# A change to a kernel

A Trainium2 kernel in raw Bass. Each change is traced through the code before it is run; then its result is given, and at the end why.

## The inputs

From the reference program:

~~~python
kernel_name = 'mk_gps_d2_gnn_r8_f0ffe3'
~~~

The reference program's inputs, by name, type and shape:

~~~text
x: float32 [3125, 512]
src: int32 [53125]
dst: int32 [53125]
edge_attr_32: float32 [53125, 32]
edge_attr_4: float32 [53125, 4]
L0_gnn_Wk: float32 [512, 512]
L0_gnn_bk: float32 [512]
L0_gnn_Wq: float32 [512, 512]
L0_gnn_bq: float32 [512]
L0_gnn_Wv: float32 [512, 512]
L0_gnn_bv: float32 [512]
L0_gnn_Wff: float32 [512, 512]
L0_gnn_bff: float32 [512]
L0_mix_qkv_w: float32 [1536, 512]
L0_mix_qkv_b: float32 [1536]
L0_mix_out_w: float32 [512, 512]
L0_mix_out_b: float32 [512]
L0_mix_ln_gamma: float32 [512]
L0_mix_ln_beta: float32 [512]
L0_ffn_Wg: float32 [512, 8]
L0_ffn_bg: float32 [8]
L0_ffn_W1: float32 [8, 512, 256]
L0_ffn_b1: float32 [8, 256]
L0_ffn_W2: float32 [8, 256, 512]
L0_ffn_b2: float32 [8, 512]
L1_gnn_W_pre0: float32 [128, 128]
L1_gnn_b_pre0: float32 [128]
L1_gnn_W_pre1: float32 [128, 128]
L1_gnn_W_nd0: float32 [128, 128]
L1_gnn_b_nd0: float32 [128]
L1_gnn_W_nd1: float32 [128, 128]
L1_gnn_W_g1: float32 [256, 256]
L1_gnn_b_g1: float32 [256]
L1_gnn_W_g2: float32 [256, 256]
L1_gnn_b_g2: float32 [256]
L1_gnn_W_f1: float32 [32, 32]
L1_gnn_W_f2: float32 [32, 512]
L1_gnn_W_s1: float32 [384, 32]
L1_gnn_W_s2: float32 [32, 512]
L1_gnn_W_o0: float32 [128, 128]
L1_gnn_b_o0: float32 [128]
L1_gnn_W_o1: float32 [128, 128]
L1_mix_W_qkv: float32 [1536, 512]
L1_mix_W_proj: float32 [512, 512]
L1_mix_b_proj: float32 [512]
L1_ffn_Wg: float32 [512, 16]
L1_ffn_bg: float32 [16]
L1_ffn_We: float32 [16, 512, 512]
L1_ffn_be: float32 [16, 512]
~~~

## The kernel

This version passes the check below. Parts that the changes do not touch are left out, as marked.

~~~python
from contextlib import ExitStack
import concourse.bass as bass
from concourse import mybir
F32 = mybir.dt.float32
I32 = mybir.dt.int32
BF16 = mybir.dt.bfloat16
F16 = mybir.dt.float16
ALU = mybir.AluOpType
ACT = mybir.ActivationFunctionType
AX = mybir.AxisListType.X
RMAX = bass.bass_isa.ReduceOp.max
P = 128
N = 3125
D = 512
NT = -(-N // P)
NP = NT * P
E = 53125
EU = 16
ET = -(-E // (P * EU)) * EU
# ... lines 20 to 31 left out
XO = -(-XS // 4) * 4
HID = 32
STATS = 7
ST = (ET * P + NT * (P - 1)) // P
SB = 20
SN = ST // SB
SQ = SB // 4
SS = SB // 2
EP = -(-ST // EU)
# ... lines 41 to 48 left out
def need(eng, sem, value):
    if isinstance(value, int) and value <= 0:
        return
    eng.wait_ge(sem, value)
# ... lines 53 to 60 left out
class Stage:
# ... lines 62 to 71 left out
    def sb(self, name, shape, dt=F32):
        return self.ctx.enter_context(self.nc.sbuf_tensor(f"{self.name}_{name}", shape, dt))
    def ps(self, name, shape, dt=F32):
        return self.ctx.enter_context(self.nc.psum_tensor(f"{self.name}_{name}", shape, dt))
# ... lines 76 to 90 left out
def norm_factors(vec, s_step, at, keep, tmp, eps=1e-5):
# ... lines 92 to 102 left out
def put_chunk(pool, io, keep, rec, s_rec, s_put, first, i, count):
    def load(j):
        need(pool, s_put[j % 3], 16 * PUT * (j // 3))
        cols = slice(PUT * (first + j), PUT * (first + j + 1))
# ... lines 107 to 112 left out
    for k in range(PUT):
        col = PUT * (first + i) + k
        pool.indirect_dma_start(
            io["slots1"], bass.IndirectOffsetOnAxis(ap=keep.row1[:, col:col + 1], axis=0), rec[:, i % 3, k, :], None,
# ... lines 117 to 120 left out
def load_consts(nc, io, keep):
    with Stage(nc, "consts") as s:
        tmp = s.sb("tmp", [P, 2, NT])
        s_c, s_st, s_v, s_r = (s.sem(n) for n in ("consts", "stats", "steps", "powers"))
        s_x = [s.sem(f"x{b}") for b in range(NB)]
        with nc.Block() as block:
# ... lines 127 to 130 left out
                xv = io["x"].rearrange("(t p) f -> p t f", p=P)
                for b in range(NB):
                    sp.dma_start(keep.X[:, U * b:U * (b + 1), :], xv[:, U * b:U * (b + 1), :]).then_inc(s_x[b], 16)
                sp.wait_ge(s_c, 32)
            @block.vector
            def _(vec):
                for n in range(NT):
# ... lines 138 to 143 stand in the diff
                vec.tensor_scalar(tmp[:, 1, :], keep.rstd[:], 1e-5, None, ALU.subtract).then_inc(s_v, 1)
                vec.wait_ge(s_r, 1)
                vec.reciprocal(keep.rstd[:], keep.rstd[:]).then_inc(s_v, 1)
                vec.wait_ge(s_v, at + 2)
                vec.tensor_tensor(tmp[:, 1, :], tmp[:, 1, :], keep.rstd[:], ALU.mult).then_inc(s_v, 1)
                vec.wait_ge(s_v, at + 3)
                vec.tensor_tensor(tmp[:, 1, :], tmp[:, 1, :], keep.rstd[:], ALU.mult).then_inc(s_v, 1)
# ... lines 151 to 160 left out
def sort_keys(vec, s_k, s_key, s_cnt, sort):
# ... lines 162 to 202 left out
        at = 14 + 3 * c
# ... lines 204 to 210 left out
    def rows():
        at = 14 + 3 * SORT_C
        vec.wait_ge(s_k, at)
        vec.tensor_copy(sort.hi[:], sort.pos[:]).then_inc(s_k, 1)
        vec.wait_ge(s_k, at + 1)
        vec.tensor_scalar(sort.lane[:], sort.hi[:], P - 1, None, ALU.bitwise_and).then_inc(s_k, 1)
        vec.tensor_scalar(sort.hi[:], sort.hi[:], -P, None, ALU.bitwise_and).then_inc(s_k, 1)
        vec.wait_ge(s_k, at + 3)
        vec.tensor_scalar(sort.pos[:], sort.lane[:], float(ST), None, ALU.mult).then_inc(s_k, 1)
        vec.wait_ge(s_k, at + 4)
        vec.scalar_tensor_tensor(sort.row[:], sort.hi[:], 1.0 / P, sort.pos[:], ALU.mult, ALU.add).then_inc(s_k, 1)
    def owners():
        at = 14 + 3 * SORT_C + 5
        vec.wait_ge(s_k, at)
        vec.tensor_scalar(sort.start[:], sort.start[:], 1.0 / P, None, ALU.mult).then_inc(s_k, 1)
        vec.wait_ge(s_k, at + 1)
        span = [1, ST, NT]
        vec.tensor_tensor(sort.reached[0:1], sort.tiles[0:1].unsqueeze(2).broadcast_to(span),
                          sort.start[0:1].unsqueeze(1).broadcast_to(span), ALU.is_ge).then_inc(s_k, 1)
        vec.wait_ge(s_k, at + 2)
        vec.tensor_reduce(sort.owner[0:1], sort.reached[0:1], AX, ALU.add).then_inc(s_k, 1)
        vec.wait_ge(s_k, at + 3)
        vec.tensor_scalar(sort.owner_of[0:1], sort.owner[0:1], -1.0, None, ALU.add).then_inc(s_k, 1)
    return member, rank, totals, bases, place, rows, owners
def front0(nc, io, keep):
    with Stage(nc, "f0") as s:
# ... lines 237 to 243 left out
        rows, xin = s.sb("rows", [P, 3, D]), s.sb("xin", [P, 2, D])
        y, e, v = s.sb("y", [P, 2, D]), s.sb("e", [P, 2, D]), s.sb("v", [P, D])
        loc_l = s.sb("loc_l", [ST // 4, 4, P], BF16)
# ... lines 247 to 252 left out
        sort.loads, sort.owner_of = 48, keep.owner
# ... lines 254 to 256 left out
        sort1.member, sort1.rank, sort1.work, sort1.tiles, sort1.owner, sort1.reached = (
            sort.member, sort.rank, sort.work, sort.tiles, sort.owner, sort.reached)
# ... lines 259 to 262 left out
        acc = [s.ps(f"acc{k}", [P, D]) for k in range(3)]
        pkv, pks, pcnt = s.ps("pkv", [P, D]), s.ps("pks", [P, D]), s.ps("pcnt", [P, D])
        s_w, s_wm = [s.sem(f"weights{k}") for k in range(3)], [s.sem(f"mixer_weights{k}") for k in range(3)]
# ... lines 266 to 274 left out
        s_slot, s_loc, s_turn, s_line_out, s_q_in, s_loc_l = (s.sem(n) for n in (
# ... lines 276 to 281 left out
        with nc.Block() as block:
            @block.sync
            def _(sp):
# ... lines 285 to 298 left out
                def tables(i):
                    for j in range(U):
# ... lines 301 to 303 left out
                        for w in range(3):
                            sp.wait_ge(s_rows, 3 * n + w + 1)
                            sp.dma_start(io["att_rows"][w][bass.ds(n * P, P), :], rows[:, w, :]).then_inc(s_store[w], 16)
                passes(sp, NB, tables)
                for w in range(3):
                    sp.wait_ge(s_mm, 3 * (NT - 1) + w + 1)
                    sp.dma_start(W[:, :, D * w:D * (w + 1)],
                                 io["w_mix0"][:, D * w:D * (w + 1)].rearrange("(c p) n -> p c n", p=P)).then_inc(s_wm[w], 16)
# ... lines 312 to 321 left out
                def queries(i):
                    rows = io["att_rows"][0].rearrange("(t p) f -> p t f", p=P)[:, U * i:U * (i + 1), :]
                    sp.dma_start(keep.Q[:, U * i:U * (i + 1), :], rows).then_inc(s_q_in, 16)
# ... lines 325 to 342 left out
            def _(pool):
# ... lines 344 to 347 left out
                def body(b):
                    for h in range(2):
                        need(pool, s_put[h], 16 * EH * b)
                        pool.tensor_copy(row_now[:, h, :], sort.row[:, bass.ds(EU * b + EH * h, EH)])
                        pool.tensor_copy(rec_now[:, h, :, :], sort.rec[:, bass.ds(EU * b + EH * h, EH), :]).then_inc(s_now, 1)
# ... lines 353 to 360 left out
            def _(vec):
# ... lines 362 to 366 left out
                def norms(n):
                    need(vec, s_tp, 2 * n)
                    need(vec, s_res, n)
                    vec.tensor_scalar(xn[:], keep.X[:, n, :], keep.mean[:, bass.ds(n, 1)],
                                      keep.rstd[:, bass.ds(n, 1)], ALU.subtract, ALU.mult).then_inc(s_xn, 1)
                    vec.wait_ge(s_xn, n + 1)
                    vec.tensor_scalar(xh[:], xn[:], keep.rstd2[:, bass.ds(n, 1)], None, ALU.mult).then_inc(s_xh, 1)
                    vec.tensor_tensor(keep.X[:, n, :], keep.X[:, n, :], xn[:], ALU.add).then_inc(s_res, 1)
                def order(n, steps):
                    member, rank, totals, bases, place, placed, owners = steps
# ... lines 377 to 393 left out
                def tables(i):
                    for j in range(U):
# ... lines 396 to 404 left out
                        for w in range(3):
                            vec.wait_ge(s_mm, 3 * n + w + 1)
                            need(vec, s_store[w], 16 * n)
                            vec.tensor_tensor(rows[:, w, :], acc[w][:], bias[:, w, :], ALU.add).then_inc(s_rows, 1)
# ... lines 409 to 411 left out
                def mix_sums(b):
# ... lines 413 to 419 left out
                    vec.tensor_tensor(y[:, 1, :], acc[1][:], bkv[:, 0, :], ALU.add).then_inc(s_y, 1)
                def mix_values(b):
                    vec.wait_ge(s_mix, 3 * b + 3)
                    vec.tensor_tensor(v[:], acc[2][:], bkv[:, 1, :], ALU.add).then_inc(s_v, 1)
# ... lines 424 to 446 left out
                vec.tensor_copy(keep.loc[:], keep.slot[:, :, 1]).then_inc(s_loc, 1)
                vec.wait_ge(s_loc, 1)
            @block.scalar
            def _(act):
                act.wait_ge(s_gb, 32)
                def tables(i):
                    for j in range(U):
# ... lines 454 to 456 left out
                        act.activation(xnT[:, (0, 1, 0, 1, 2)[j], :], tpn[:], ACT.Copy).then_inc(s_xT, 1)
# ... lines 458 to 480 left out
                act.activation(loc_l[:], tph[0:ST // 4, :].rearrange("c (k p) -> c k p", k=4), ACT.Copy).then_inc(s_loc_l, 1)
            @block.tensor
            def _(pe):
# ... lines 484 to 527 left out
                def queries(b, k, i):
                    pe.wait_ge(s_x[k], 16 * (i + 1))
                    if isinstance(b, int) and b == 0:
                        pe.wait_ge(s_wm[0], 16)
# ... lines 532 to 537 left out
                def row_product(b, k, w, s_read, count):
                    need(pe, s_read, count)
                    if isinstance(b, int) and b == 0:
                        pe.wait_ge(s_wm[w], 16)
# ... lines 542 to 569 left out
                pe.wait_ge(s_loc, 1)
# ... lines 571 to 573 left out
def owned(nc, engine, keep, b):
    regs = []
    for j in range(SQ):
        _, four = nc.values_load_multi_w_load_instructions(
            keep.owner[0:1, bass.ds(SB * b + 4 * j, 4)], engines=[engine], min_val=0, max_val=NT - 1,
            skip_runtime_bounds_check_because="each owner counts the starts of 25 blocks that a tile has reached, less one, and the first starts at 0")
        regs.extend(four)
    return regs
def scores0(nc, io, keep):
    with Stage(nc, "s0") as s:
# ... lines 584 to 586 left out
        away, same = s.sb("away", [P, 2, D]), s.sb("same", [P, SQ, D])
# ... lines 588 to 595 left out
        s_bc, s_away, s_same, s_mm, s_prod, s_att = (s.sem(n) for n in (
            "destinations", "distances", "same", "expanded", "edge_products", "scores"))
        with nc.Block() as block:
            @block.sync
            def _(sp):
                sp.dma_start(neg[:], io["neg"][:, :]).then_inc(s_neg, 16)
                lines = io["loc_l"].rearrange("(q a) p -> q (a p)", a=4)
                def body(b):
                    for j in range(SQ):
                        need(sp, s_bc, SQ * (b - 1) + j + 1)
                        sp.dma_start(line[:, j, :], lines[bass.ds(SQ * b + j, 1), :]).then_inc(s_line[j], 16)
# ... lines 607 to 622 left out
            def _(vec):
                vec.memset(ones1[:], 1.0).then_inc(s_const, 1)
                def product(b, k):
# ... lines 626 to 628 left out
                    vec.tensor_tensor(krow[:, k % SS, :], pq[k % 5][:], krow[:, k % SS, :], ALU.mult).then_inc(s_prod, 1)
# ... lines 630 to 665 left out
            def _(pe):
# ... lines 667 to 681 left out
                def body(b):
                    node = owned(nc, mybir.EngineType.PE, keep, b)
# ... lines 684 to 715 left out
def messages0(nc, io, keep):
    with Stage(nc, "m0") as s:
# ... lines 718 to 720 left out
        away, same = s.sb("away", [P, 2, 4, P]), s.sb("same", [P, SQ, 4, P])
        pm = [s.ps(f"pm{k}", [P, 2 * D]) for k in range(4)]
# ... lines 723 to 726 left out
        s_away, s_same, s_msg, s_mm, s_add = (s.sem(n) for n in ("distances", "same", "messages", "products", "added"))
        with nc.Block() as block:
# ... lines 729 to 746 left out
            def _(vec):
                vec.memset(keep.acc[:], 0.0).then_inc(s_clear, 1)
                vec.wait_ge(s_clear, 1)
                def message(b, k):
                    t = SB * b + k
                    vec.wait_ge(s_g[k % SS], 16 * (2 * b + k // SS + 1))
                    rows = by_head(vrow[:, k % SS, :])
                    weights = keep.att[:, bass.ds(t, 1), :].rearrange("p t h -> p (t h)")
                    vec.tensor_tensor(rows, rows, over_head(weights), ALU.mult).then_inc(s_msg, 1)
                def add(t, k, node):
                    vec.wait_ge(s_mm, t + 1)
                    need(vec, s_add, t)
                    vec.tensor_tensor(keep.acc[:, node, :], keep.acc[:, node, :], pm[k % 4][:, 0:ACCW], ALU.add).then_inc(s_add, 1)
                message(0, 0)
                message(0, 1)
                def body(b):
                    node = owned(nc, mybir.EngineType.DVE, keep, b)
# ... lines 764 to 817 left out
def merge0(nc, io, keep):
    with Stage(nc, "g0") as s:
# ... lines 820 to 827 left out
        s_st, s_sm, s_agg, s_o, s_po, s_ta, s_to, s_aT, s_oT, s_mm, s_x = (s.sem(n) for n in (
# ... lines 829 to 876 left out
                def add(i, j):
                    n = U * i + j
                    vec.wait_ge(s_mm, n + 1)
                    vec.wait_ge(s_res, n + 1)
                    vec.tensor_tensor(keep.X[:, n, :], keep.X[:, n, :], pout[j % 2][:], ALU.add).then_inc(s_x, 1)
                    vec.wait_ge(s_x, n + 1)
                    vec.bn_stats(keep.stats[:, n, :], keep.X[:, n, :])
# ... lines 884 to 963 left out
def gates0(nc, io, keep):
    with Stage(nc, "r0") as s:
        RING, HOT = 2 * U, 4
# ... lines 967 to 981 left out
        padded, rows = s.sb("padded", [P, NX0], I32), s.sb("rows", [P, 2, NT], I32)
        pos, row, tile = (s.sb(n, [P, 2, NT]) for n in ("pos", "row", "tile"))
        reached, owner = s.sb("reached", [1, XO, NX0]), s.sb("owner", [1, XO])
# ... lines 985 to 994 left out
        s_row = [s.sem(f"row_out{k}") for k in range(RING)]
        s_rec, s_put = ([s.sem(f"{n}{r}") for r in range(3)] for n in ("records_in", "records_put"))
        with nc.Block() as block:
# ... lines 998 to 1130 left out
            def _(act):
                act.wait_ge(s_w, 48)
                for i in range(NB):
                    for j in range(U):
                        act.wait_ge(s_tp, U * i + j + 1)
                        need(act, s_l, 2 * (i - 1))
                        act.activation(xT[:, i % 2, :, P * j:P * (j + 1)], tp[j][:].rearrange("p (c n) -> p c n", c=KC),
                                       ACT.Copy).then_inc(s_xT, 1)
# ... lines 1139 to 1177 left out
def expert_regs(nc, engine, keep, n):
    _, four = nc.values_load_multi_w_load_instructions(
        keep.expert_of[0:1, n:n + 4], engines=[engine], min_val=0, max_val=NX0 - 1,
        skip_runtime_bounds_check_because="each owner counts the starts of 8 experts that a tile has reached, less one, and the first starts at 0")
    return four
def experts0(nc, io, keep):
    with Stage(nc, "e0") as s:
# ... lines 1185 to 1189 left out
        tp, py = ([s.ps(f"{n}{k}", [P, D]) for k in range(2)] for n in ("tp", "py"))
        ph, tg = ([s.ps(f"{n}{k}", [P, D]) for k in range(2)] for n in ("ph", "tg"))
        s_x, s_out, s_back = ([s.sem(f"{n}{k}") for k in range(r)] for n, r in (("gathered", RX), ("row_out", RY), ("row_back", RG)))
        s_tp, s_xT, s_h, s_pre, s_hid, s_tg, s_hT, s_mm, s_y, s_a0, s_a1 = (s.sem(n) for n in (
            "transposed", "xT", "hidden", "biased", "gelus", "gelusT", "hT", "products", "rows", "first_added", "second_added"))
        with nc.Block() as block:
# ... lines 1196 to 1219 left out
            def _(vec):
                expert = []
                def first(n):
                    if n % 4 == 0:
                        expert.extend(expert_regs(nc, mybir.EngineType.DVE, keep, n))
                    vec.wait_ge(s_h, n + 1)
# ... lines 1226 to 1236 left out
                def add(n, k):
                    q = 2 * n + k
                    vec.wait_ge(s_back[q % RG], 16 * (q // RG + 1))
                    if k == 1:
                        vec.wait_ge(s_a0, n + 1)
                    vec.scalar_tensor_tensor(keep.X[:, n, :], back[:, q % RG, :], keep.gates[:, k, n:n + 1], keep.X[:, n, :],
                                             ALU.mult, ALU.add).then_inc(s_a1 if k else s_a0, 1)
# ... lines 1244 to 1252 left out
            def _(act):
                def turned(n):
                    act.wait_ge(s_tp, n + 1)
                    need(act, s_h, n - 1)
                    act.activation(xT[:, n % 2, :], tp[n % 2][:], ACT.Copy).then_inc(s_xT, 1)
                def gelu(n):
                    act.wait_ge(s_pre, n + 1)
                    need(act, s_tg, n - 1)
                    act.activation(hid[:, n % 2, :], pre[:, n % 2, :], ACT.Gelu_apprx_tanh).then_inc(s_hid, 1)
                def hiddenT(n):
                    act.wait_ge(s_tg, n + 1)
                    need(act, s_mm, n - 1)
                    act.activation(hT[:, n % 2, :], tg[n % 2][:, 0:QF], ACT.Copy).then_inc(s_hT, 1)
# ... lines 1266 to 1274 left out
            def _(pe):
# ... lines 1276 to 1283 left out
                def hidden(n):
# ... lines 1285 to 1291 left out
                    ins.then_inc(s_h, 1)
                def turn_hidden(n):
                    pe.wait_ge(s_hid, n + 1)
# ... lines 1295 to 1316 left out
def tables1(nc, io, keep):
    with Stage(nc, "t1") as s:
# ... lines 1319 to 1335 left out
        s_sq, s_n1, s_g1, s_g1T, s_g2, s_g2T, s_x1, s_nd, s_row = (s.sem(n) for n in (
# ... lines 1337 to 1341 left out
        with nc.Block() as block:
            @block.sync
            def _(sp):
# ... lines 1345 to 1351 left out
                def body(i):
# ... lines 1353 to 1356 left out
                    sp.dma_start(by_d[:, bass.ds(U * i, U), :], drow[:]).then_inc(s_rout, 16)
                    sp.wait_ge(s_prow, U * (i + 1))
                    sp.wait_ge(s_row, U * (i + 1))
                    sp.dma_start(by_s[:, bass.ds(U * i, U), :], srow[:]).then_inc(s_rout, 16)
# ... lines 1361 to 1372 left out
            def _(vec):
                def body(i):
                    for j in range(U):
# ... lines 1376 to 1378 left out
                        vec.tensor_scalar(xn[:, j, :], keep.X[:, n, :], keep.mean[:, bass.ds(n, 1)],
                                          keep.rstd[:, bass.ds(n, 1)], ALU.subtract, ALU.mult).then_inc(s_xn, 1)
# ... lines 1381 to 1397 left out
                    for j in range(U):
                        vec.wait_ge(s_nd, U * i + j + 1)
                        vec.tensor_tensor(srow[:, j, 3 * P:4 * P], pr[j % 2][:, 0:P], b_nd0[:], ALU.add)
                        vec.tensor_copy(srow[:, j, 4 * P:SW], pr[j % 2][:, P:D]).then_inc(s_row, 1)
                passes(vec, NB, body)
            @block.scalar
            def _(act):
# ... lines 1405 to 1409 left out
                def body(i):
                    need(act, s_xout, 16 * U * i)
                    need(act, s_x1, i)
                    for j in range(U):
                        n = U * i + j
                        act.wait_ge(s_tp, n + 1)
                        act.activation(xT[:, :, P * j:P * (j + 1)], tp[j % 2][:].rearrange("p (c n) -> p c n", c=KC),
                                       ACT.Copy).then_inc(s_xT, 1)
# ... lines 1418 to 1423 left out
                    for j in range(U):
                        act.wait_ge(s_pr, U * i + j + 1)
                        act.activation(drow[:, j, :], pr[j % 2][:, 0:DW], ACT.Copy).then_inc(s_drow, 1)
# ... lines 1427 to 1438 left out
            def _(pe):
                def body(i):
# ... lines 1441 to 1479 left out
                    for j in range(U):
                        n = U * i + j
                        if j >= 2:
                            pe.wait_ge(s_row, n - 1)
# ... lines 1484 to 1489 left out
def mixer1(nc, io, keep):
    with Stage(nc, "x1") as s:
        BANKS = 5
# ... lines 1493 to 1497 left out
        acc = [s.ps(f"acc{k}", [P, D]) for k in range(BANKS)]
# ... lines 1499 to 1503 left out
        s_mm, s_q, s_k, s_v, s_kv, s_end = (s.sem(n) for n in ("products", "queries", "keys", "values", "kv", "blocks"))
        rec = s.sb("rec", [P, 3, PUT, RW])
        s_rec, s_put = ([s.sem(f"{n}{r}") for r in range(3)] for n in ("records_in", "records_put"))
        with nc.Block() as block:
# ... lines 1508 to 1533 left out
            def _(vec):
                vec.memset(ones[:], 1.0).then_inc(s_const, 1)
                vec.memset(zeros[:], 0.0).then_inc(s_const, 1)
                def body(i):
                    for j in range(U):
# ... lines 1539 to 1542 left out
                        vec.tensor_scalar(q[:, j, :], acc[3 * j % BANKS][:], 0.0, DH ** -0.5, ALU.max, ALU.add).then_inc(s_q, 1)
                        vec.wait_ge(s_mm, 3 * n + 2)
                        need(vec, s_kv, n - U + 1)
                        ins = vec.tensor_scalar(k_[:, j, :], acc[(3 * j + 1) % BANKS][:], 0.0, DH ** -0.5, ALU.max, ALU.add)
# ... lines 1547 to 1555 left out
                vec.memset(keep.acc[:], 0.0)
# ... lines 1557 to 1564 left out
            def _(act):
# ... lines 1566 to 1568 left out
                def body(i):
                    for j in range(U):
# ... lines 1571 to 1573 left out
                        act.activation(v[:, j, :], acc[(3 * j + 2) % BANKS][:], ACT.Copy).then_inc(s_v, 1)
# ... lines 1575 to 1580 left out
            def _(pe):
# ... lines 1582 to 1584 left out
                def products(i, j):
                    n = U * i + j
                    pe.wait_ge(s_x[j], 16 * (i + 1))
                    for w in range(3):
# ... lines 1589 to 1593 left out
                        for f in range(KC):
                            for c in range(KC) if w == 0 or f == 0 else ():
                                if w == 0:
                                    ins = pe.matmul(acc[b][:, P * f:P * (f + 1)], W[:, c, P * f:P * (f + 1)],
                                                    xT[:, j, P * c:P * (c + 1)], start=c == 0, stop=c == KC - 1)
                                else:
                                    ins = pe.matmul(acc[b][:], xT[:, j, P * c:P * (c + 1)], W[:, c, D * w:D * (w + 1)],
# ... lines 1601 to 1613 left out
                def body(i):
                    for j in range(U):
                        n = U * i + j
                        products(i, j)
                        if not (isinstance(n, int) and n == 0):
                            sums(i, (j - 1) % U, n - 1)
                passes(pe, NB, body)
# ... lines 1621 to 1629 stand in the diff
        rec = s.sb("rec", [P, EU // B, B, RW])
        tag, loc = s.sb("tag", [P, 2, B], I32), s.sb("loc", [P, 2, B])
        srow, drow = s.sb("srow", [P, S, SW]), s.sb("drow", [P, SD, DW])
        ipT, attrT = s.sb("ipT", [P, BW]), s.sb("attrT", [HID, BW])
        soft, hid = s.sb("soft", [2 * HID, BW]), s.sb("hid", [2 * HID, 2, BW])
# ... lines 1635 to 1651 stand in the diff
            if isinstance(b, int) and not 0 <= EU * b + k < ST:
                return None
            return b + k // EU, k % EU
        def steps(b):
            return range(ST - EU * b) if isinstance(b, int) and b == EP - 1 else range(EU)
        def bodies(eng, body):
            body(0)
            with eng.Fori(1, EP - 2) as b:
                body(b)
            body(EP - 2)
            body(EP - 1)
        with nc.Block() as block:
            @block.sync
            def _(sp):
                sp.dma_start(numbers[:], io["numbers"][:, :]).then_inc(s_num, 16)
                records = io["slots1"].rearrange("(p t) k -> p t k", p=P)
                def body(b):
                    for k in steps(b):
                        if k % B == 0:
                            need(sp, s_msg, EU * (b - 1) + k + B)
                            sp.dma_start(rec[:, k // B], records[:, bass.ds(EU * b + k, B), :]).then_inc(s_rec[k // B], 16)
                bodies(sp, body)
            @block.gpsimd
            def _(pool):
                def gather(b, k):
                    t = EU * b + k
                    if k % B == 0:
                        pool.wait_ge(s_rec[k // B], 16 * (b + 1))
                    need(pool, s_msg, t - S + 1)
                    need(pool, s_h, 4 * b + k // B - 1)
                    pool.sem_inc(s_go, 1)
                    for n, row, table in ((1, drow[:, k % SD, :], io["drow"]), (0, srow[:, k % S, :], io["srow"])):
                        pool.indirect_dma_start(
# ... lines 1685 to 1713 stand in the diff
                vec.tensor_scalar(w_c[:], w_c[:], 1.0 / 3.0, None, ALU.mult).then_inc(s_pre, 1)
                w_dot = w_2[HID:2 * HID, 0:P]
                vec.tensor_scalar(w_dot, w_dot, 3.0 ** -0.5, None, ALU.mult).then_inc(s_pre, 1)
                vec.wait_ge(s_pre, 2)
                vec.wait_ge(s_num, 16)
                st = Steps(vec, s_st, DV)
                def pair(b, k):
                    vec.wait_ge(s_g[k], 32 * (b + 1))
                    vectors = drow[:, k % SD, 0:3 * P]
                    vec.tensor_tensor(vectors, vectors, srow[:, k % S, 0:3 * P], ALU.mult).then_inc(s_prod, 1)
                def hidden(b, k):
                    q = 4 * b + k // B
                    vec.wait_ge(s_soft, 3 * (q + 1))
                    need(vec, s_wm, B * (q - 1))
                    vec.scalar_tensor_tensor(hid[:, k // B % 2, :], ph[:], 0.0, soft[:], ALU.max, ALU.add).then_inc(s_hid, 1)
                def equals(b, k):
# ... lines 1730 to 1732 left out
                    need(vec, s_same, q - 1)
                    vec.tensor_scalar(tag[:, par, :], rec[:, k // B, :, 2].bitcast(I32), FAR + P - 1, None, ALU.bitwise_and).then_inc(s_loc, 1)
                    vec.wait_ge(s_loc, 2 * q + 1)
                    vec.tensor_copy(loc[:, par, :], tag[:, par, :]).then_inc(s_loc, 1)
                    vec.wait_ge(s_loc, 2 * q + 2)
                    need(vec, s_seg, B * (q - 1))
                    vec.tensor_tensor(same[:, par], numbers[:].unsqueeze(1).broadcast_to([P, B, P]),
                                      loc[:, par, :].unsqueeze(2).broadcast_to([P, B, P]), ALU.is_equal).then_inc(s_same, 1)
                def message(b, k):
                    t, par = EU * b + k, k % 2
                    st.begin(t)
                    ws, msgs, x = w[:, par, :], msg[:, par, :], xs[:, par, :]
                    x0 = srow[:, k % S, 3 * P:4 * P]
                    def three(x):
                        return x.rearrange("p (c u) -> p c u", c=3)
                    vec.wait_ge(s_xs, t + 1)
                    st.did(vec.tensor_tensor(x[:, 0:P], xd[:, par, 0:P], xd[:, par, P:2 * P], ALU.add))
                    vec.wait_ge(s_wf, t + 1)
                    vec.tensor_tensor(ws, pws[par][:], ws, ALU.mult).then_inc(s_w2, 1)
                    st.wait()
                    st.did(vec.tensor_tensor(x[:, 0:P], x[:, 0:P], xd[:, par, 2 * P:3 * P], ALU.add))
                    vec.wait_ge(s_w2, t + 1)
                    need(vec, s_seg, t - 1)
                    st.did(vec.tensor_tensor(x0w[:, par, :], x0, ws[:, 3 * P:D], ALU.mult))
                    st.did(vec.tensor_tensor(three(msgs[:, 2 * P:P + D]), three(x[:, 2 * P:P + D]),
                                             ws[:, 2 * P:3 * P].unsqueeze(1).broadcast_to([P, 3, P]), ALU.mult))
                    vec.wait_ge(s_st, DV * t + 2)
                    st.did(vec.tensor_tensor(msgs[:, 0:2 * P], x[:, 0:2 * P], ws[:, 0:2 * P], ALU.mult))
                    vec.wait_ge(s_st, DV * t + 4)
                    for c in range(3):
                        m = msgs[:, P * (c + 2):P * (c + 3)]
# ... lines 1764 to 1769 stand in the diff
                for k in range(B, PAIR):
                    pair(0, k)
                hidden(0, 0)
                def body(b):
                    for k in steps(b):
                        if there := at(b, k + PAIR):
# ... lines 1776 to 1785 stand in the diff
                act.dma_start(w_f1[:], io["w_f1"][:, :]).then_inc(s_w, 16)
                for c, part in enumerate((3, 0, 2, 1)):
                    cols, of = slice(P * c, P * (c + 1)), slice(P * part, P * (part + 1))
                    act.dma_start(w_2[0:HID, cols], io["w_s2"][:, of]).then_inc(s_w, 16)
                    act.dma_start(w_2[HID:2 * HID, cols], io["w_f2"][:, of]).then_inc(s_w, 16)
                act.preload_act_table_set("natural_log_exp_and_others")
                act.wait_ge(s_w, 160)
                def scaled(b, k):
                    t, par = EU * b + k, k % 2
                    act.wait_ge(s_g[k], 32 * (b + 1))
                    need(act, s_msg, t - 1)
                    act.sem_inc(s_go2, 1)
                    act.activation(xs[:, par, P:P + D], srow[:, k % S, 3 * P:SW], ACT.Copy, scale=rec[:, k // B, k % B, 3:4])
                    for c in range(3):
                        ins = act.activation(xd[:, par, P * c:P * (c + 1)], srow[:, k % S, P * (4 + c):P * (5 + c)], ACT.Copy,
                                             scale=rec[:, k // B, k % B, 4 + c:5 + c])
                    ins.then_inc(s_xs, 1)
                def factor(b, k):
                    t, par = EU * b + k, k % 2
                    act.wait_ge(s_wm, t + 1)
                    act.activation(w[:, par, :], pwf[par][:], ACT.Copy).then_inc(s_wf, 1)
                def turn(b, k):
                    q = 4 * b + k // B
                    act.wait_ge(s_at, q + 1)
                    need(act, s_h, q)
                    act.activation(attrT[:], pat[:], ACT.Copy).then_inc(s_atT, 1)
                    act.wait_ge(s_ip, B * (q + 1))
                    act.activation(ipT[:], pip[:], ACT.Copy).then_inc(s_ipT, 1)
                def soften(b, k):
                    q = 4 * b + k // B
                    act.wait_ge(s_h, q + 1)
                    need(act, s_hid, q)
                    act.activation(soft[:], ph[:], ACT.Abs).then_inc(s_soft, 1)
                    act.wait_ge(s_soft, 3 * q + 1)
# ... lines 1820 to 1838 stand in the diff
                            soften(*there)
                        if there := at(b, k + 1):
# ... lines 1841 to 1848 stand in the diff
                def inner(b, k):
                    t = EU * b + k
                    pe.wait_ge(s_prod, t + 1)
                    if k % B == 0:
                        need(pe, s_ipT, 4 * b + k // B)
                    for c in range(3):
                        ins = pe.matmul(pip[:, P * (k % B):P * (k % B + 1)], drow[:, k % SD, P * c:P * (c + 1)], keep.ident[:],
                                        start=c == 0, stop=c == 2)
                    ins.then_inc(s_ip, 1)
                def attributes(b, k):
                    q = 4 * b + k // B
                    pe.wait_ge(s_rec[k // B], 16 * (b + 1))
                    need(pe, s_atT, q)
                    for n in range(B):
                        ins = pe.transpose(pat[:, P * n:P * (n + 1)], rec[:, k // B, n, RW - HID:RW], keep.ident[:])
                    ins.then_inc(s_at, 1)
                def hidden(b, k):
                    q = 4 * b + k // B
                    pe.wait_ge(s_atT, q + 1)
                    pe.wait_ge(s_ipT, q + 1)
                    need(pe, s_hid, q)
# ... lines 1870 to 1874 left out
                    ins.then_inc(s_h, 1)
                def weights(b, k):
                    t, par, cols = EU * b + k, k // B % 2, slice(P * (k % B), P * (k % B + 1))
                    pe.wait_ge(s_hid, 4 * b + k // B + 1)
                    need(pe, s_w2, t - 1)
                    pe.matmul(pws[k % 2][:], hid[0:HID, par, cols], w_2[0:HID, :], start=True, stop=True)
                    pe.matmul(pwf[k % 2][:], hid[HID:2 * HID, par, cols], w_2[HID:2 * HID, :], start=True, stop=True).then_inc(s_wm, 1)
                def sums(b, k):
                    t = EU * b + k
# ... lines 1884 to 1890 stand in the diff
                    inner(0, k)
                attributes(0, 0)
                hidden(0, 0)
                for k in range(B, PAIR - 1):
                    inner(0, k)
                weights(0, 0)
                def body(b):
                    for k in steps(b):
                        if there := at(b, k + 1):
                            weights(*there)
                        if there := at(b, k - 1):
                            sums(*there)
                        if there := at(b, k + PAIR - 1):
                            inner(*there)
                        if k % B == 0 and (there := at(b, k + B)):
                            attributes(*there)
                        if k % B == 1 and (there := at(b, k + 3)):
                            hidden(*there)
                bodies(pe, body)
                sums(*at(EP - 1, ST - EU * (EP - 1) - 1))
def merge1(nc, io, keep):
    with Stage(nc, "g1") as s:
# ... lines 1913 to 1919 left out
        s_st, s_x0, s_agg, s_o, s_po, s_ta, s_to, s_aT, s_oT, s_mm, s_x = (s.sem(n) for n in (
            "steps", "x_scalars", "edges", "mixed", "attended", "edgesT", "mixedT", "aT", "oT", "products", "x"))
        with nc.Block() as block:
            @block.sync
            def _(sp):
                def body(i):
                    for j in range(U):
# ... lines 1927 to 1930 left out
                        rows = bass.ds(n * P, P)
                        sp.dma_start(own[:, j, :], io["srow"][rows, 3 * P:SW]).then_inc(s_in[j], 16)
                        sp.dma_start(q[:, j, :], io["qT"][n]).then_inc(s_in[j], 16)
                        sp.dma_start(xin[:, j, :], io["x_kept"][rows, :]).then_inc(s_in[j], 16)
                passes(sp, NB, body)
            @block.vector
            def _(vec):
                st = Steps(vec, s_st, 2)
                def sum_edges(i, j):
                    n = U * i + j
                    vec.wait_ge(s_in[j], 48 * (i + 1))
                    vec.tensor_tensor(own[:, j, :], keep.acc[:, n, :], own[:, j, :], ALU.add).then_inc(s_agg, 1)
# ... lines 1943 to 1952 left out
                def add(i, j):
                    n = U * i + j
                    vec.wait_ge(s_mm, n + 1)
                    x = keep.X[:, n, :]
                    vec.tensor_tensor(x[:, 0:P], xin[:, j, 0:P], pout[j % 2][:, 0:P], ALU.add).then_inc(s_x0, 1)
                    vectors = x[:, P:D].rearrange("p (u c) -> p c u", c=3)
                    before = xin[:, j, P:D].rearrange("p (u c) -> p c u", c=3)
                    vec.tensor_tensor(vectors, before, pout[j % 2][:, P:D].rearrange("p (c u) -> p c u", c=3),
                                      ALU.add).then_inc(s_x, 1)
                    vec.wait_ge(s_x, n + 1)
                    vec.wait_ge(s_x0, n + 1)
                    vec.bn_stats(keep.stats[:, n, :], x)
# ... lines 1965 to 1977 left out
            def _(act):
# ... lines 1979 to 1981 left out
                def body(i):
                    for j in range(U):
# ... lines 1984 to 1986 left out
                        act.activation(aT[:, j, :], tpa[:], ACT.Copy).then_inc(s_aT, 1)
                        act.wait_ge(s_to, n + 1)
                        act.activation(oT[:, j, :], tpo[:], ACT.Copy).then_inc(s_oT, 1)
# ... lines 1990 to 2032 left out
def route1(nc, io, keep):
    with Stage(nc, "r1") as s:
# ... lines 2035 to 2040 left out
        s_w, s_f, s_xn, s_tp, s_xT, s_sum, s_mean, s_l, s_st, s_e = (s.sem(n) for n in (
            "weights", "valid_factors", "normed", "transposed", "xT", "sums", "mean", "logits", "steps", "exps"))
        s_out = [s.sem(f"xT_out{j}") for j in range(U)]
        with nc.Block() as block:
# ... lines 2045 to 2057 left out
            def _(act):
                def body(i):
                    for j in range(U):
# ... lines 2061 to 2064 left out
                        act.activation(xT[:, j, :], tp[j % 2][:], ACT.Copy).then_inc(s_xT, 1)
                passes(act, NB, body)
                act.wait_ge(s_st, 4)
                act.activation(l[:], l[:], ACT.Exp).then_inc(s_e, 1)
            @block.vector
            def _(vec):
                vec.tensor_tensor(keep.rstd[:], keep.rstd[:], keep.valid[:], ALU.mult).then_inc(s_f, 1)
                vec.wait_ge(s_f, 1)
                def body(i):
                    for j in range(U):
                        n = U * i + j
                        need(vec, s_tp, n - U + 1)
                        vec.tensor_scalar(xn[:, j, :], keep.X[:, n, :], keep.mean[:, bass.ds(n, 1)],
                                          keep.rstd[:, bass.ds(n, 1)], ALU.subtract, ALU.mult).then_inc(s_xn, 1)
# ... lines 2079 to 2130 left out
def linear1(nc, io, keep):
    with Stage(nc, "l1") as s:
# ... lines 2133 to 2135 left out
        s_w, s_mm, s_y, s_o = s.sem("weights"), s.sem("products"), s.sem("biased"), s.sem("rows")
        s_x = [s.sem(f"xT_in{j}") for j in range(U)]
        s_out = [s.sem(f"out{j}") for j in range(U)]
        with nc.Block() as block:
            @block.sync
            def _(sp):
                e = sp.value_load(keep.expert[0:1, 0:1], min_val=0, max_val=NX1 - 1)
                sp.dma_start(W[:], io["we"][bass.ds(e, 1)].rearrange("a (c p) n -> p (a c) n", p=P)).then_inc(s_w, 16)
                sp.dma_start(be[:], io["be"][bass.ds(e, 1)].rearrange("a n -> (a n)").partition_broadcast(P)).then_inc(s_w, 16)
# ... lines 2145 to 2177 left out
            def _(act):
                def body(i):
                    for j in range(U):
                        n = U * i + j
                        act.wait_ge(s_o, n + 1)
                        rows = N - P * (NT - 1) if last_tile(n) else P
                        act.dma_start(io["out"][bass.ds(P * n, rows), :], out[0:rows, j, :]).then_inc(s_out[j], 16)
# ... lines 2185 to 2189 left out
def program(nc, io, stop=99):
    with Stage(nc, "keep") as s:
        keep = Kept()
        keep.X = s.sb("x", [P, NT, D])
        keep.ident = s.sb("ident", [P, P])
        keep.stats = s.sb("stats", [P, NT, 6])
        keep.mean, keep.rstd, keep.rstd2 = (s.sb(n, [P, NT]) for n in ("mean", "rstd", "rstd2"))
        keep.valid = s.sb("valid", [P, NT])
        keep.row1, keep.owner1 = s.sb("row1", [P, ET], I32), s.sb("owner1", [1, ST + 4], I32)
# ... lines 2199 to 2204 left out
        with Stage(nc, "keep0") as s0:
# ... lines 2206 to 2208 left out
            with ExitStack() as early:
                keep.sort.rec = early.enter_context(nc.sbuf_tensor("sort_rec", [P, ET, 2], I32))
                keep.sort.key, keep.sort.idx, keep.sort.hi, keep.sort.lane = (
                    early.enter_context(nc.sbuf_tensor(f"sort_{n}", [P, ET], I32)) for n in ("key", "idx", "hi", "lane"))
                keep.sort.group, keep.sort.pos = (early.enter_context(nc.sbuf_tensor(f"sort_{n}", [P, ET], F32)) for n in ("group", "pos"))
            keep.att = s0.sb("att", [P, ST, H])
            with Stage(nc, "queries") as s1:
                with ExitStack() as early:
                    keep.sort.member, keep.sort.rank = (early.enter_context(nc.sbuf_tensor(f"sort_{n}", [P, NT, ET], F16)) for n in ("member", "rank"))
                    keep.sort.work = early.enter_context(nc.sbuf_tensor("sort_work", [P, NT, SORT_W], F32))
                    keep.sort.tiles, keep.sort.owner = (early.enter_context(nc.sbuf_tensor(f"sort_{n}", [1, ST], F32)) for n in ("tiles", "owner"))
                with ExitStack() as early:
                    keep.sort.reached = early.enter_context(nc.sbuf_tensor("sort_reached", [1, ST, NT], F16))
# ... lines 2222 to 2226 left out
                keep.acc = s2.sb("acc", [P, NT, ACCW])
# ... lines 2228 to 2359 left out
~~~

## The check

Each version is built for the chip and then run in the instruction-level simulator with its race detector on. The run must end, and the outputs must be finite and agree with the reference within bounds. A version can fail by a data race, a semaphore race, a deadlock, NaN or inf, wrong values, a read of memory that it has not written, or a refusal by the build. The simulator fills memory that was never written with NaN and refuses most reads of bytes that still belong to an earlier tile. The race detector takes semaphore waits and drains, with what follows from them, as order. Queue order serves between TensorE's matmuls and transposes, except in the row-tile case below; on another engine it does not order a compute instruction's write after an earlier compute instruction's read, whatever the distance. It also counts as data races, when nothing orders them, two engines on one PSUM bank and 32-partition quadrant, reads included; two matmuls from different row tiles of one tiling mode into one bank and quadrant; and two Pool instructions in which different Q7 cores both read or both write the same 16 partitions, the cores being counted from each operand's start partition. A wait on an engine's compute instruction covers its earlier compute instructions. Most reads of SBUF or PSUM bytes last written under another tensor's name are refused, padding included.

## Change 1, to the kernel above

~~~diff
--- before.py
+++ after.py
@@ -138,6 +138,7 @@
                     vec.wait_ge(s_x[n // U], 16)
                     ins = vec.bn_stats(keep.stats[:, n, :], keep.X[:, n, :])
                 ins.then_inc(s_st, 1)
+                vec.memset(keep.owner1[:, 0:4], 0)
                 vec.wait_ge(s_st, 1)
                 at = norm_factors(vec, s_v, 0, keep, tmp)
                 vec.wait_ge(s_v, at)
@@ -1621,9 +1622,9 @@
                 sums(NB - 1, U - 1, NT - 1)
 def edges1(nc, io, keep):
     with Stage(nc, "m1") as s:
-        S, R, B = EU, 4, 4
+        S, B = EU, 4
         SD = EH
-        GATHER, PAIR, LAG = 10, 8, 4
+        GATHER, PAIR = 10, 8
         BW = B * P
         w_c, w_f1, w_2 = s.sb("w_c", [P, HID]), s.sb("w_f1", [HID, HID]), s.sb("w_2", [2 * HID, D])
         numbers = s.sb("numbers", [P, P])
@@ -1635,17 +1636,17 @@
         w = s.sb("w", [P, 2, D])
         xs, xd = s.sb("xs", [P, 2, P + D]), s.sb("xd", [P, 2, 3 * P])
         x0w = s.sb("x0w", [P, 2, P])
-        msg, same, out = s.sb("msg", [P, 2, P + D]), s.sb("same", [P, 2, B, P]), s.sb("out", [P, R, D])
+        msg, same = s.sb("msg", [P, 2, P + D]), s.sb("same", [P, 2, B, P])
         pip, ph, pm, pat = s.ps("pip", [P, D]), s.ps("ph", [2 * HID, D]), s.ps("pm", [P, D]), s.ps("pat", [HID, D])
         pws, pwf = ([s.ps(f"{n}{k}", [P, D]) for k in range(2)] for n in ("pws", "pwf"))
         s_w, s_pre, s_num = s.sem("weights"), s.sem("prepared"), s.sem("node_numbers")
         s_rec = [s.sem(f"records{j}") for j in range(EU // B)]
         s_g = [s.sem(f"gathered{k}") for k in range(S)]
         s_go = s.sem("go")
-        s_prod, s_ip, s_ipT, s_at, s_atT, s_h, s_soft, s_hid, s_wm, s_wf, s_w2, s_xs, s_st, s_loc, s_same, s_msg, s_seg, s_row, s_add = (
+        s_prod, s_ip, s_ipT, s_at, s_atT, s_h, s_soft, s_hid, s_wm, s_wf, s_w2, s_xs, s_st, s_loc, s_same, s_msg, s_seg, s_add = (
             s.sem(n) for n in ("pair_products", "inner", "innerT", "attributes", "attributesT", "hidden_sums", "soft_steps", "hidden",
                                "weight_products", "factors", "edge_weights", "scaled", "steps", "locals", "same", "messages", "sums",
-                               "rows", "added"))
+                               "added"))
         s_go2 = s.sem("go_scalar")
         DV = 5
         def at(b, k):
@@ -1685,29 +1686,13 @@
                             row, None, table,
                             bass.IndirectOffsetOnAxis(ap=rec[:, k // B, k % B, n:n + 1].bitcast(I32), axis=0),
                         ).then_inc(s_g[k % S], 16)
-                def add(t, k, node):
-                    pool.wait_ge(s_row, t + 1)
-                    need(pool, s_add, t)
-                    pool.tensor_tensor(keep.acc[:, node, :], keep.acc[:, node, :], out[:, k % R, :], ALU.add).then_inc(s_add, 1)
-                def owners(b, k):
-                    _, four = nc.values_load_multi_w_load_instructions(
-                        keep.owner1[0:1, bass.ds(EU * b + k, LAG)], engines=[mybir.EngineType.Pool], min_val=0, max_val=NT - 1,
-                        skip_runtime_bounds_check_because="each owner counts the starts of 25 blocks that a tile has reached, less one, and the first starts at 0")
-                    return four
                 def body(b):
                     for k in steps(b):
                         if there := at(b, k + GATHER):
                             gather(*there)
-                        if at(b, k - LAG):
-                            if k % LAG == 0:
-                                node = owners(b, k)
-                            add(EU * b + k - LAG, k, node[k % LAG])
                 for k in range(GATHER):
                     gather(0, k)
                 bodies(pool, body)
-                node = owners(0, ST)
-                for k in range(LAG):
-                    add(ST - LAG + k, k, node[k])
             @block.vector
             def _(vec):
                 vec.wait_ge(s_w, 16 * 10)
@@ -1764,6 +1749,15 @@
                         ins = vec.scalar_tensor_tensor(m, x0w[:, par, :], rec[:, k // B, k % B, 4 + c:5 + c], m, ALU.mult, ALU.add)
                     ins.then_inc(s_msg, 1)
                     st.end()
+                def add(t, node):
+                    vec.wait_ge(s_seg, t + 1)
+                    need(vec, s_add, t)
+                    vec.tensor_tensor(keep.acc[:, node, :], keep.acc[:, node, :], pm[:], ALU.add).then_inc(s_add, 1)
+                def owners(b, k):
+                    _, four = nc.values_load_multi_w_load_instructions(
+                        keep.owner1[0:1, bass.ds(EU * b + k + 2, B)], engines=[mybir.EngineType.DVE], min_val=0, max_val=NT - 1,
+                        skip_runtime_bounds_check_because="each owner counts the starts of 25 blocks that a tile has reached, less one, and the first starts at 0")
+                    return four
                 for k in range(B):
                     pair(0, k)
                 equals(0, 0)
@@ -1776,10 +1770,17 @@
                             pair(*there)
                         if k % B == 1 and (there := at(b, k + 3)):
                             equals(*there)
+                        if k % B == 0:
+                            node = owners(b, k)
                         message(b, k)
+                        if at(b, k - 2):
+                            add(EU * b + k - 2, node[k % B])
                         if k % B == 2 and (there := at(b, k + 2)):
                             hidden(*there)
                 bodies(vec, body)
+                node = owners(0, ST - 2)
+                for k in range(2):
+                    add(ST - 2 + k, node[2 + k])
             @block.scalar
             def _(act):
                 act.dma_start(w_c[:], io["w_s1"][2 * P:3 * P, :]).then_inc(s_w, 16)
@@ -1820,19 +1821,12 @@
                     act.activation(soft[:], soft[:], ACT.Exp, scale=-1.0).then_inc(s_soft, 1)
                     act.wait_ge(s_soft, 3 * q + 2)
                     act.activation(soft[:], soft[:], ACT.Ln, scale=0.5, bias=0.5).then_inc(s_soft, 1)
-                def rows(b, k):
-                    t = EU * b + k
-                    act.wait_ge(s_seg, t + 1)
-                    need(act, s_add, t - R + 1)
-                    act.activation(out[:, k % R, :], pm[:], ACT.Copy).then_inc(s_row, 1)
                 turn(0, 0)
                 soften(0, 0)
                 scaled(0, 0)
                 factor(0, 0)
                 def body(b):
                     for k in steps(b):
-                        if there := at(b, k - 2):
-                            rows(*there)
                         if k % B == 1 and (there := at(b, k + 3)):
                             turn(*there)
                         if k % B == 2 and (there := at(b, k + 2)):
@@ -1841,8 +1835,6 @@
                             scaled(*there)
                             factor(*there)
                 bodies(act, body)
-                rows(*at(EP - 1, ST - EU * (EP - 1) - 2))
-                rows(*at(EP - 1, ST - EU * (EP - 1) - 1))
             @block.tensor
             def _(pe):
                 pe.wait_ge(s_pre, 2)
@@ -1884,7 +1876,7 @@
                     mine = same[:, k // B % 2, k % B, :]
                     pe.wait_ge(s_same, 4 * b + k // B + 1)
                     pe.wait_ge(s_msg, t + 1)
-                    need(pe, s_row, t)
+                    need(pe, s_add, t)
                     pe.matmul(pm[:], mine, msg[:, k % 2, P:P + D], start=True, stop=False)
                     pe.matmul(pm[:, 0:P], mine, msg[:, k % 2, 0:P], start=False, stop=True).then_inc(s_seg, 1)
                 for k in range(B):
~~~

### Trace

1. The diff, hunk by hunk.
- `load_consts`: DVE memset of `keep.owner1[:, 0:4]`, int32, one partition.
- `edges1` constants: `R` and `LAG` are dropped. `out` (4 x 512 fp32, 8 KiB per partition) and semaphore `s_row` are dropped.
- Pool: `add`, `owners` and the four tail adds are removed; only gathers stay.
- DVE: new `add(t, node)` reads PSUM `pm` and updates `keep.acc`. New `owners` reads `owner1[EU*b+k+2 : +4]` when `k % B == 0`. `add` of tile t-2 follows `message(t)`, and two adds form the tail.
- ACT: `rows` (pm to `out`) is removed, with both tail calls.
- PE: `sums` waits on `s_add >= t` in place of `s_row >= t`.

2. Sizes. NT = 25. ET = 26*16 = 416. ST = (53248 + 3175)//128 = 440. EP = 28. The bodies are 0, a loop over 1..25, then 26 and 27, the last with 440 - 432 = 8 steps. `owner1` has 444 columns. SBUF use shrinks by 8 KiB, so space closes.

3. Does the new index name the same tile? The old Pool code added tile EU*b+k-4 with the element at EU*b+k, so tile t's owner is at column t+4. New: at b=0, k=0 columns 2..5 are loaded. Step k=2 adds tile 0 with `node[2]`, column 4, which is correct. At k=4, columns 6..9 are loaded; step 4 adds tile 2 with `node[0]`, column 6, and step 5 adds tile 3 with column 7. In the loop at b=10, k=8, columns 170..173 are loaded, and tile 166 takes column 170. In body 27 at k=4, columns 438..441 are loaded; steps 436..439 add tiles 434..437. The tail `owners(0, ST - 2)` loads 440..443; `node[2]` is column 442 for tile 438 and `node[3]` is 443 for tile 439. The last column is 443 of 444, in bounds. Each tile 0..439 is added once.

4. Are columns 2 and 3 written before the first load? The old code first loaded at b=0, k=4, from column 4. The new load at b=0, k=0 touches columns 2 and 3. The memset writes 0..3 under the name `owner1`, whose allocation is in the outer `keep` stage. The line that writes the remaining columns is left out, but the old indexing places tile 0 at column 4, and its data was already read there. The two zeros lie within 0..NT-1 and are not used by an add, since `at(0, -2)` and `at(0, -1)` give None.

5. Does the memset upset `load_consts`? It follows the last `bn_stats`, whose `s_st` increment is attached to that instruction. Nothing printed in that block touches `owner1`. It carries no increment itself, and its reader is in a much later block; `vec.memset(keep.acc[:], 0.0)` in `mixer1` likewise crosses a block end to its users. On DVE, `s_st`'s count is unchanged. No count shifts.

6. Operands. `add` takes one SBUF tensor and one PSUM tensor, both [P, 512] fp32, with output to SBUF. The Trainium skill's PSUM page permits VectorE at most one tensor input from PSUM, so this is legal. The former `out` row was also D wide, so `keep.acc[:, node, :]` matches.

7. Is `pm` protected? Writer: `sums(t)` waits `s_add >= t`, then two matmuls, the second incrementing `s_seg`. Reader: `add(t)` waits `s_seg >= t+1`. For t=0 neither needs a prior add. For t=1, PE waits s_add 1, i.e. `add(0)` has finished reading. For t=439 PE waits 439, i.e. `add(438)`. DVE is now the only reader, as the ACT copy is gone. The eight PSUM tensors (`pip`, `ph`, `pm`, `pat`, two `pws`, two `pwf`) fill eight banks, one each. No collision on the bank.

8. Could consecutive adds into one node read stale sums? The DVE queue alone does not make this safe, by the Trainium skill's Vector page. `need(vec, s_add, t)` waits for all earlier adds, and each add increments once. This closes the read-after-write, and `s_add` has one incrementing engine.

9. Does the move create a cycle? At DVE step t: `pair(t+8)`, perhaps `equals`, `message(t)`, `add(t-2)`, perhaps `hidden`. At PE step t: `weights(t+1)`, `sums(t-1)`, `inner(t+7)`, perhaps `attributes` or `hidden`. `sums(t-1)` now needs `add(t-2)` from DVE step t. So nothing before that add may need PE work after `sums(t-1)` in step t.
- `message(t)` needs `s_seg >= t-1`, i.e. `sums(t-2)` of PE step t-1, and weights(t), issued in PE step t-1 before it.
- It also needs `scaled(t)` and `factor(t)`, ACT step t-1. Before them may come `turn` at step 4q+1, needing inner products through 4q+7 (PE step 4q) and attributes from PE step 4q; or `soften` at 4q+2, needing PE hidden of step 4q+1. Both belong to PE steps at most t-2.
- `equals` at step 4q+1 waits `s_seg >= 4q`, i.e. `sums(4q-1)` of PE step 4q, which needs `add(4q-2)` of DVE step 4q, already passed.

10. The other tight places. PE `inner(4q+8)` in step 4q+1 waits `s_ipT >= q+2`, from ACT `turn` in step 4q+1. That ACT step is preceded by `factor(4q+1)`, fed by weights of PE step 4q. DVE `hidden` at step 4q+2 comes after the add; it needs `soften` of ACT step 4q+2, which needs PE hidden of step 4q+1. PE there first passes `sums(4q)`, needing `message(4q)` and `add(4q-1)` of DVE step 4q+1, both earlier. Pool gather of t+8 is issued at Pool step t-2 and needs `s_msg >= t-7` and hidden through q. No cycle appears.

11. First and last trips. Step 0: message(0), no add. Step 2: message(2) needs `sums(0)` (PE step 1, no add needed), then `add(0)`. End: DVE step 439 does `add(437)`; PE `sums(438)` needs s_add 438, satisfied. Tail: `add(438)` after s_seg 439, then PE's final `sums(439)` needs s_add 439, then `add(439)` after s_seg 440. It ends.

12. Did a removed wait protect another buffer? The dropped ACT wait on `s_seg` could have guarded `w`, `xs`, `xd`. `scaled(t)` waits `s_msg >= t-1`, so message(t-2) is done before both it and the following `factor(t)`. For `pwf`, `weights(t)` waits `s_w2 >= t-1`, and that product waited on `s_wf`. `msg` and `x0w` rest on `s_seg >= t-1` in `message`. The dropped Pool waits: `srow` slots rest on `s_msg >= t-15`; `drow` slots rest on `s_h` covering the group two back, and so `inner(t-8)`. `rec` refill rests on `s_msg`. All remain printed. `s_g[k]` is raised again only after message(t), which follows both waits on it.

13. Weighing. No fault was found. The riskiest access is DVE's read of `pm` with a single bank, closed by `need(pe, s_add, t)` against `vec.wait_ge(s_seg, t + 1)`; the added load of columns 2 and 3 is closed by the memset. Residual risk lies in the unseen owner writer and in DVE register use (16 loaded values per loop body, below the 20 of `messages0`). The forecast is a pass.

Verdict before the run: it passes the check (chance of passing: 90 in 100).

### Result

The version passed the check. It also gave the right result on a Trainium2 chip.

## Why change 1 passed

A near version read memory that it had not written, or went out of bounds:

~~~text
RuntimeError: Attempt to read data for sbuf tensor keep_owner1 (id: 14) accessed memory that's partially uninitialized
~~~

From that version to this one:

~~~diff
--- before.py
+++ after.py
@@ -139,4 +139,5 @@
                     ins = vec.bn_stats(keep.stats[:, n, :], keep.X[:, n, :])
                 ins.then_inc(s_st, 1)
+                vec.memset(keep.owner1[:, 0:4], 0)
                 vec.wait_ge(s_st, 1)
                 at = norm_factors(vec, s_v, 0, keep, tmp)
~~~

`owners` in `edges1` now loads `keep.owner1[0:1, bass.ds(EU * b + k + 2, B)]`, so its first load, at b=0 and k=0, takes columns 2 to 5. Columns 2 and 3 lie before the owner of tile 0 in column 4. The Pool code first loaded at k=4, from column 4, and never touched them.

The added `vec.memset(keep.owner1[:, 0:4], 0)` in `load_consts` writes them. The near version lacks only that line, and the simulator stops with `keep_owner1` "partially uninitialized". The message names the tensor but not the reader; the first load on DVE is likely. The deciding rule comes from the message and the stated check: every byte that a load reads must have been written, even if no `add` uses the value. The zeros are never used, because `at(0, -2)` and `at(0, -1)` return None.

The other risk is the single bank `pm`, now read by DVE instead of ACT. `vec.wait_ge(s_seg, t + 1)` orders `add(t)` after the matmuls of tile t, and `need(pe, s_add, t)` keeps the matmuls of tile t behind `add(t-1)`. `need(vec, s_add, t)` orders consecutive updates of `keep.acc`; the Trainium skill's VectorE page says that DVE's queue and DRAIN do not make a read-after-write safe.

The trace in hindsight. The forecast was right. Step 4 decided it: it found that the first load reaches columns 2 and 3 and tied them to the memset, which the near version's run confirms. Steps 3, 7 and 9 to 11 recount correctly: tiles 0 to 439 are each added once, the last load takes columns 440 to 443 of 444, and no wait cycle appears. Step 4 relied on left-out lines for the writer of column 4 onward, and step 13 guessed that DVE's registers suffice by comparing 16 loaded values with 20 in `messages0`. The pass settles both doubts for this kernel in the simulator, and the right result on the chip agrees.

To carry over. When a batched load of indices moves to an earlier step or offset, check its first and last window for elements nobody wrote, including those whose values are never used.
